# A change to a kernel

A Trainium2 kernel in raw Bass. Each change is traced through the code before it is run; then its result is given, and at the end why.

## The inputs

From the reference program:

~~~python
kernel_name = 'mk_sandwich_d1_jaxref_r8_7b5ef3'
~~~

The reference program's inputs, by name, type and shape:

~~~text
L0_attn_x: float32 [4, 512, 128]
L0_attn_Wq: float32 [128, 128]
L0_attn_bq: float32 [128]
L0_attn_Wk: float32 [128, 128]
L0_attn_bk: float32 [128]
L0_attn_Wv: float32 [128, 128]
L0_attn_bv: float32 [128]
L0_attn_Wo: float32 [128, 128]
L0_attn_bo: float32 [128]
L0_attn_rel_bias: float32 [32, 16]
L0_attn_W1: float32 [128, 128]
L0_attn_b1: float32 [128]
L0_attn_W2: float32 [128, 128]
L0_attn_b2: float32 [128]
L0_ffn_ln_scale: float32 [128]
L0_ffn_ln_bias: float32 [128]
L0_ffn_gate_w: float32 [8, 128]
L0_ffn_Wg: float32 [8, 128, 256]
L0_ffn_Wu: float32 [8, 128, 256]
L0_ffn_Wd: float32 [8, 256, 128]
L0_ffn_sWg: float32 [128, 256]
L0_ffn_sWu: float32 [128, 256]
L0_ffn_sWd: float32 [256, 128]
~~~

## The kernel

This version passes the check below. Parts that the changes do not touch are left out, as marked.

~~~python
from contextlib import ExitStack
import numpy as np
import concourse.bass as bass
from concourse import mybir
ALU = mybir.AluOpType
ACT = mybir.ActivationFunctionType
AX = mybir.AxisListType
F32 = mybir.dt.float32
F32R = mybir.dt.float32r
BF16 = mybir.dt.bfloat16
U32 = mybir.dt.uint32
P = 128
D = 128
NT = 16
NG = 4
HT = 4
G16 = 16
DH = 8
TL = 32
NPOS = G16 * TL
KT = 4
NE = 8
INTER = 256
NX = NE + 1
EPS = 1e-5
STACK = 48
MAXROW = 96
MW = NPOS + 12
NEAR = 1023
LAG_B = 4
PE_SLOT = {"abT": 1, "ff1": 3, "mt": 5, "ff2": 5, "wo": 10, "xfT": 16, "pv": 2}
ACT_SLOT = {"abT": 1, "ff1": 3, "u": 9, "xf": 13, "ab": 14, "pv": 15, "xfT": 16}
DVE_SLOT = {"permQ": 0, "permK": 1, "mt": 6, "z": 7, "rec": 7, "sf": 7, "mul": 7, "mf": 7, "att": 7, "nf": 9,
            "s1": 11, "y": 11, "m1": 11, "sa": 11, "v1": 11, "ma": 11, "n1": 13, "na": 13}
SCORE_BANK = [0, 1, 2] * 5 + [1]
LAG_C = 12
def build(nc, x, ident, wq, wk, wv, bq, bk, bvt, wo, bo, w1, b1, w2, b2, relb, onehot,
          lns, lnb, gate, iota8, wexp, out):
    n_step = NT + 4
    biasF = nc.dram_tensor("biasF", [16, 1024], F32, kind="Internal").ap()
    stackQ = nc.dram_tensor("stackQ", [6, DH, G16, NT * P], BF16, kind="Internal").ap()
    stackK = nc.dram_tensor("stackK", [6, DH, G16, NT * P], BF16, kind="Internal").ap()
    attD = nc.dram_tensor("attD", [NT, P, NPOS], F32, kind="Internal").ap()
    weightD = nc.dram_tensor("weightD", [NT, NE, P], F32, kind="Internal").ap()
    relD = nc.dram_tensor("relD", [NG, P, NPOS], F32, kind="Internal").ap()
    with ExitStack() as ctx:
        def sb(name, shape, dt=F32):
            return ctx.enter_context(nc.sbuf_tensor(name, shape, dt))
        def sem(name):
            return ctx.enter_context(nc.semaphore(name))
        bank = [ctx.enter_context(nc.psum_tensor(f"bank{n}", [P, 512], F32)) for n in range(8)]
        score_ps, scoreT_ps = [bank[0], bank[1], bank[5]], bank[2:4]
        pv_ps, m0_ps, m1_ps, m2_ps = bank[4:8]
        ident_s = sb("ident_s", [P, P])
        wq_s, wk_s, wv_s = sb("wq_s", [P, P]), sb("wk_s", [P, P]), sb("wv_s", [P, P])
        wo_s, w1_s, w2_s = sb("wo_s", [P, P]), sb("w1_s", [P, P]), sb("w2_s", [P, P])
        bq_s, bk_s, b1_s = sb("bq_s", [P, 1]), sb("bk_s", [P, 1]), sb("b1_s", [P, 1])
        lns_s, lnb_s = sb("lns_s", [P, 1]), sb("lnb_s", [P, 1])
        bv_s, bo_s, b2_s = sb("bv_s", [P, TL]), sb("bo_s", [P, D]), sb("b2_s", [P, D])
        gate_s, gates_s = sb("gate_s", [P, NE]), sb("gates_s", [P, NE])
        iota_s = sb("iota_s", [P, NE])
        relb_s = sb("relb_s", [32, 16])
        pad = sb("pad", [P, 96])
        mhalf = sb("mhalf", [P, NT])
        cb_s = sb("cb_s", [P, NE])
        wh = sb("wh", [P, NX, 768], F32R)
# ... lines 67 to 69 left out
        x1_s = sb("x1_s", [P, NT, D])
        va = sb("va", [P, NT, HT * KT, DH])
# ... lines 72 to 79 left out
        rs4 = sb("rs4", [P, 4])
        x0g = sb("x0g", [P, 4, D])
        arena = sb("arena", [P, 10752])
        x0T = arena[:, 0:512]
        qf = arena[:, 512:1536].rearrange("p (a x) -> p a x", a=2)
        rem = arena[:, 1536:2560].rearrange("p (a x) -> p a x", a=2)
        parts = arena[:, 2560:4096].bitcast(BF16).rearrange("p (a c x) -> p a c x", a=2, c=3)
        rawQ, rawK = (arena[0:STACK, 4096 + 2048 * n:6144 + 2048 * n].bitcast(BF16)
                      .rearrange("r (h g x) -> r h g x", h=2, g=G16) for n in range(2))
        toep = arena[:, 4096:4096 + 4 * MW].rearrange("p (j x) -> p j x", j=HT)
        vt4 = arena[:, 6400:6912].rearrange("p (h b d) -> p h b d", h=HT * KT, b=NG)
        rel_sb = arena[:, 6912:7424]
        onehot_s = arena[0:32, 7424:8448]
        f_sb = arena[0:16, 8448:9472]
        with nc.sbuf_tensor("wraw", [P, NX, 768], F32) as wraw:
            pass
        with ExitStack() as early:
            stQ = [early.enter_context(nc.sbuf_tensor(f"stQ{n}", [P, HT, NPOS], BF16)) for n in range(4)]
            stK = [early.enter_context(nc.sbuf_tensor(f"stK{n}", [P, HT, NPOS], BF16)) for n in range(4)]
# ... lines 99 to 103 left out
        E = arena[:, 0:4096].rearrange("p (r x) -> p r x", r=8)
# ... lines 105 to 139 left out
        W = arena[:, 5120:5248].rearrange("p (t e) -> p t e", t=NT)
        zs, ta, tb = (arena[:, 5248 + 16 * n:5264 + 16 * n] for n in range(3))
        wn = arena[:, 5312:5344].rearrange("p (r t) -> p r t", r=2)
        names = """pcst perm id_in x_in w_in w_att_in w_moe_in st0 mv0 ve0 pw0 ap0 x0b_done trT evT q_mm k_mm v_mm qf0 hi0 r0 mid0 lo0
            va0 stk_w f_mm f_ev f_w toep_in vt_done rel_mm rel_ev rel_w wh_done wl_done cst gs_done cb_mm cb_done zeros_done zerosq_done ones_done
            s_mm s_max mt_mm mt_hi mt_lo mx_in st_mm e_done pv_mm pv_ev at_w at_in vap_done
            rec_done mul_done att_done wo_mm y_done sa_done ma_done pa_done na_done ab_done abT_mm abT_ev abb_done
            ff1_mm ff1_ev ff2_mm z_done sf_done mf_done vf_done pf_done nf_done u_done x1_done s1_done m1_done v1_done
            p1_done n1_done rs1_done var1_done xf_done xfT_mm xfT_ev xhi_ev xlo_done lg_mm lg_ev
            r_chain r_exp r_pow W_done wT_mm wT_ev w_w wb_ones gu_mm sg_done hf_done hw_done hh_done
            hl_done y_mm yT_ev yT_mm acc_chain fin_st fin_pw fin_u fin_o out_w""".split()
        S = {n: sem(n) for n in names}
        stk_in = [sem(f"stk_in{n}") for n in range(2)]
        wb_in = [sem(f"wb_in{n}") for n in range(NX)]
        def after(e, name, val):
            if not (isinstance(val, int) and val <= 0):
                e.wait_ge(S[name], val)
        pads = iter(range(96))
        def settle(ve):
            place = next(pads)
            ve.memset(pad[:, place:place + 1], 0.0)
        def steps(e, body):
            for u in range(4):
                body(0, u, True)
            with e.Fori(1, NG) as i:
                for u in range(4):
                    body(i, u, False)
            for u in range(4):
                body(NG, u, True)
        def groups(e, body):
            body(0)
            with e.Fori(1, NG) as g:
                body(g)
        class Lag:
            def __init__(self, i, u, static, lag):
                q, r = divmod(u - lag, 4)
                self.r, self.par, self.q = r, r % 2, i + q
                self.t = 4 * self.q + r
                self.on = not static or 0 <= self.t < NT
        block = ctx.enter_context(nc.Block())
        @block.sync
        def _(sp):
            sp.dma_start(x_s[:], x.rearrange("(t p) d -> p t d", p=P)).then_inc(S["x_in"], 16)
            sp.dma_start(ident_s[:], ident).then_inc(S["id_in"], 16)
            for dst, src in ((wq_s, wq), (wk_s, wk), (wv_s, wv), (bq_s, bq), (bk_s, bk), (bv_s, bvt), (bo_s, bo)):
                sp.dma_start(dst[:], src).then_inc(S["w_in"], 16)
            sp.dma_start(relb_s[:], relb).then_inc(S["w_att_in"], 16)
            sp.dma_start(onehot_s, onehot).then_inc(S["w_att_in"], 16)
            for dst, src in ((wo_s, wo), (w1_s, w1), (b1_s, b1), (w2_s, w2), (b2_s, b2), (lns_s, lns), (lnb_s, lnb),
                             (gate_s, gate), (iota_s, iota8)):
                sp.dma_start(dst[:], src).then_inc(S["w_att_in"], 16)
            sp.dma_start(wraw[:], wexp).then_inc(S["w_moe_in"], 16)
            def write_parts(g):
                for a, dst in ((0, stackQ), (1, stackK)):
                    after(sp, "lo0", 2 * g + a + 1)
                    view = dst.rearrange("c d g x -> (d g) c x")[:, :, bass.ds(g * 512, 512)]
                    if a == 0:
                        sp.dma_start(view[:, 0:3, :], parts[:, 0, 0:1, :].to_broadcast([P, 3, 512])).then_inc(S["stk_w"], 16)
                        sp.dma_start(view[:, 3:5, :], parts[:, 0, 1:2, :].to_broadcast([P, 2, 512])).then_inc(S["stk_w"], 16)
                        sp.dma_start(view[:, 5:6, :], parts[:, 0, 2:3, :]).then_inc(S["stk_w"], 16)
                    else:
                        sp.dma_start(view[:, 0:3, :], parts[:, 1, 0:3, :]).then_inc(S["stk_w"], 16)
                        sp.dma_start(view[:, 3:5, :], parts[:, 1, 0:2, :]).then_inc(S["stk_w"], 16)
                        sp.dma_start(view[:, 5:6, :], parts[:, 1, 0:1, :]).then_inc(S["stk_w"], 16)
            groups(sp, write_parts)
            after(sp, "f_ev", 2)
            sp.dma_start(biasF, f_sb).then_inc(S["f_w"], 16)
            after(sp, "f_w", 16)
            def relative_windows(g):
                after(sp, "rel_mm", g)
                for g4 in range(4):
                    window = bass.AP(tensor=biasF.tensor, offset=biasF.offset + g4 + g * 4096,
                                     ap=[[G16, TL], [1024, HT], [1, MW]])
                    sp.dma_start(toep[32 * g4:32 * g4 + 32], window).then_inc(S["toep_in"], 16)
                after(sp, "rel_ev", g + 1)
                sp.dma_start(relD[bass.ds(g, 1)].rearrange("o p x -> (o p) x"), rel_sb).then_inc(S["rel_w"], 16)
            groups(sp, relative_windows)
            after(sp, "stk_w", 16 * 24)
            after(sp, "rel_w", 16 * NG)
            after(sp, "rel_mm", NG)
            def load(T):
                t = T.t
                after(sp, "perm", 2 * (t - 1))
                for dst, src in ((rawQ, stackQ), (rawK, stackK)):
                    sp.dma_start(dst[:, T.par], src.rearrange("c d g x -> (c d) g x")[:, :, bass.ds(t * P, P)]).then_inc(stk_in[T.par], 16)
            def body(i, u, static):
                T = Lag(i, u, static, 0)
                if T.on:
                    load(T)
                T = Lag(i, u, static, 2)
                if T.on:
                    after(sp, "mt_lo", T.t + 1)
                    for c in range(2):
                        sp.dma_start(stQ[T.r][MAXROW + c:MAXROW + c + 1], mxT[:, T.par, c, :]).then_inc(S["mx_in"], 16)
                T = Lag(i, u, static, 3)
                if T.on:
                    after(sp, "at_w", 16 * (T.t + 1))
                    base = attD.offset + T.t * (P * NPOS)
                    ap = [[TL, P], [TL * NPOS, HT], [1, TL]]
                    for c in (0, DH):
                        src = bass.AP(tensor=attD.tensor, offset=base + c * NPOS, ap=ap)
                        sp.dma_start(nd[:, T.par, c // DH, :], src).then_inc(S["at_in"], 16)
                    src = bass.AP(tensor=relD.tensor, offset=relD.offset + T.r * (P * NPOS) + T.q * (DH * NPOS), ap=ap)
                    sp.dma_start(nd[:, T.par, 2, :], src).then_inc(S["at_in"], 16)
# ... lines 244 to 248 left out
            def store_results(g):
                after(sp, "fin_o", g + 1)
                sp.dma_start(out_v[:, bass.ds(g * 4, 4), :], o_sb).then_inc(S["out_w"], 16)
            def group(g, tail):
                for n in range(1, NX):
                    if tail:
                        after(sp, "hw_done", 18 * (g - 1) + 2 * n + 2)
                    src = bass.AP(tensor=weightD.tensor, offset=weightD.offset + g * (4 * NE * P) + (n - 1) * P,
                                  ap=[[0, P], [NE * P, 4], [1, P]])
                    sp.dma_start(wb[:, n].rearrange("p (t x) -> p t x", t=4), src).then_inc(wb_in[n], 16)
                if tail:
                    store_results(g - 1)
# ... lines 261 to 266 left out
        def _(po):
            po.memset(mhalf[:], -0.5).then_inc(S["pcst"], 1)
            po.memset(vap[:, :, :, DH:], 1.0).then_inc(S["pcst"], 1)
            after(po, "w_in", 16 * 7)
            after(po, "pcst", 2)
            def normalised_input(g):
                after(po, "ve0", g + 1)
                po.tensor_tensor(rs4[:], ve4[:], mhalf[:, 0:4], ALU.pow).then_inc(S["pw0"], 1)
                after(po, "ap0", 4 * g + 4)
                with_bias = x0b[:, bass.ds(g * 4, 4), :]
                po.tensor_tensor(with_bias, x0g[:], bo_s[:].rearrange("p (o d) -> p o d", o=1).to_broadcast([P, 4, D]),
                                 ALU.add).then_inc(S["x0b_done"], 1)
            groups(po, normalised_input)
            for e in range(NX):
                after(po, "wh_done", e + 1)
                po.tensor_tensor(wl[:, e, :], wraw[:, e, :], wh[:, e, :].bitcast(F32), ALU.subtract).then_inc(S["wl_done"], 1)
                if e % 2 == 1 and e < 8:
                    g = e // 2
                    after(po, "va0", NG)
                    after(po, "rel_mm", g)
                    src = va[:].rearrange("p (b r) h d -> p r h b d", r=4)[:, g]
                    po.tensor_copy(vt4, src).then_inc(S["vt_done"], 1)
            after(po, "wl_done", NX)
            after(po, "vt_done", NG)
            for n in range(4):
                po.memset(stK[n][:], 0.0).then_inc(S["zeros_done"], 1)
            after(po, "zeros_done", 4)
            for n in range(4):
                po.memset(stK[n][MAXROW:MAXROW + 2], 1.0).then_inc(S["ones_done"], 1)
            after(po, "ones_done", 4)
            def body(i, u, static):
                T = Lag(i, u, static, 1)
                if T.on:
                    after(po, "pv_mm", 4 * (T.t - 1))
                    po.tensor_copy(vap[:, T.par, :, 0:DH], va[:, bass.ds(T.t, 1)].rearrange("p o h d -> p (o h) d")).then_inc(S["vap_done"], 1)
                F = Lag(i, u, static, 4)
                A = Lag(i, u, static, 3)
                if F.on:
                    after(po, "vf_done", F.t + 1)
                    po.tensor_tensor(rsf[:], vfe[:], mhalf[:, 0:1], ALU.pow).then_inc(S["pf_done"], 1)
                    after(po, "u_done", F.t + 1)
                    po.tensor_tensor(x1_s[:, bass.ds(F.t, 1), :].rearrange("p o d -> p (o d)"), uu[:],
                                     x_s[:, bass.ds(F.t, 1), :].rearrange("p o d -> p (o d)"), ALU.add).then_inc(S["x1_done"], 1)
                if F.on:
                    after(po, "v1_done", F.t + 1)
                    po.tensor_tensor(rst[:], v1e[:], mhalf[:, 0:1], ALU.pow).then_inc(S["p1_done"], 1)
                if A.on:
                    after(po, "ma_done", A.t + 1)
                    po.tensor_tensor(rsa[:], mva[:, 1:2], mhalf[:, 0:1], ALU.pow).then_inc(S["pa_done"], 1)
                if F.on:
                    after(po, "xfT_ev", F.t + 1)
                    po.tensor_tensor(xlo[:, bass.ds(F.t * P, P)], x0b[:, bass.ds(F.t, 1), :].rearrange("p o d -> p (o d)"), xhi[:, bass.ds(F.t * P, P)].bitcast(F32),
                                     ALU.subtract).then_inc(S["xlo_done"], 1)
                if A.on:
                    after(po, "ab_done", A.t + 1)
                    po.tensor_tensor(abb2[:, A.par], ab[:], b2_s[:], ALU.add).then_inc(S["abb_done"], 1)
            after(po, "w_att_in", 16 * 11)
            steps(po, body)
            after(po, "r_chain", 3)
            po.tensor_tensor(tb, ta, mhalf[:], ALU.pow).then_inc(S["r_pow"], 1)
            def low_parts(g, n):
                for h in range(2):
                    after(po, "hh_done", 18 * g + 2 * n + h + 1)
                    po.tensor_tensor(hl[:, n % 3, h], hw[:, h], hh[:, n % 3, h].bitcast(F32), ALU.subtract).then_inc(S["hl_done"], 1)
            def rescale(g):
                after(po, "fin_st", g + 1)
                po.tensor_tensor(rs4[:], ve4[:], mhalf[:, 0:4], ALU.pow).then_inc(S["fin_pw"], 1)
            def add_x1(g):
                after(po, "fin_u", 4 * g + 4)
                after(po, "out_w", 16 * g)
                po.tensor_tensor(o_sb, lnu, x1_s[:, bass.ds(g * 4, 4), :], ALU.add).then_inc(S["fin_o"], 1)
            def group(g, tail):
                for n in range(NX):
                    low_parts(g, n)
                    if tail and n == 4:
                        rescale(g - 1)
                    if tail and n == 6:
                        add_x1(g - 1)
# ... lines 345 to 350 left out
        def _(ve):
            ve.memset(pv_ps[:], 0.0).then_inc(S["cst"], 1)
            after(ve, "x_in", 16)
            after(ve, "w_in", 16 * 7)
            def split_inputs(g):
                settle(ve)
                for k in range(4):
                    ve.bn_stats(st6[:, k, :], x_s[:, bass.ds(g * 4 + k, 1), :].rearrange("p o d -> p (o d)")).then_inc(S["st0"], 1)
                after(ve, "st0", 4 * g + 4)
                settle(ve)
                for k in range(4):
                    ve.bn_aggr(mv4[:, k, :], st6[:, k, :]).then_inc(S["mv0"], 1)
                after(ve, "mv0", 4 * g + 4)
                ve.tensor_scalar(ve4[:], mv4[:, :, 1], EPS, None, ALU.add).then_inc(S["ve0"], 1)
                after(ve, "pw0", g + 1)
                after(ve, "x0b_done", g)
                after(ve, "trT", g)
                for k in range(4):
                    ve.tensor_scalar(x0g[:, k], x_s[:, bass.ds(g * 4 + k, 1), :].rearrange("p o d -> p (o d)"),
                                     mv4[:, k, 0:1], rs4[:, k:k + 1], ALU.subtract, ALU.mult).then_inc(S["ap0"], 1)
                for a in range(2):
                    after(ve, "qf0", 4 * g + 2 * a + 2)
                    ve.tensor_tensor(rem[:, a], qf[:, a], parts[:, a, 0], ALU.subtract).then_inc(S["r0"], 1)
                    after(ve, "r0", 2 * g + a + 1)
                    ve.tensor_copy(parts[:, a, 1], rem[:, a]).then_inc(S["mid0"], 1)
                    after(ve, "mid0", 2 * g + a + 1)
                    ve.tensor_tensor(parts[:, a, 2], rem[:, a], parts[:, a, 1], ALU.subtract).then_inc(S["lo0"], 1)
                after(ve, "v_mm", g + 1)
                for kt in range(KT):
                    ve.tensor_tensor(
                        va[:, bass.ds(g * 4, 4), kt::KT, :].rearrange("p t h d -> p (t h) d"),
                        m2_ps[:].rearrange("p (h k d) -> p h k d", h=16, k=KT)[:, :, kt, :],
                        bv_s[:, 8 * kt:8 * kt + 8].rearrange("p (o d) -> p o d", o=1).to_broadcast([P, 16, 8]),
                        ALU.add).then_inc(S["va0"], 1)
            groups(ve, split_inputs)
            after(ve, "w_att_in", 16 * 11)
            ve.tensor_scalar(gates_s[:], gate_s[:], lns_s[:], None, ALU.mult).then_inc(S["gs_done"], 1)
            after(ve, "cb_mm", 1)
            ve.tensor_copy(cb_s[:], m1_ps[:, 0:NE]).then_inc(S["cb_done"], 1)
            for e in range(NX):
                after(ve, "w_moe_in", 16)
                ve.tensor_copy(wh[:, e, :], wraw[:, e, :]).then_inc(S["wh_done"], 1)
            def body(i, u, static):
                L = Lag(i, u, static, 0)
                C = Lag(i, u, static, 1)
                A = Lag(i, u, static, 3)
                F = Lag(i, u, static, 4)
                for k in range(16):
# ... lines 399 to 405 left out
                    B = Lag(i, u, static, 0 if k >= LAG_B else 1)
# ... lines 407 to 483 left out
            def link(ins):
                links[0] += 1
                ins.then_inc(S["r_chain"], 1)
                ve.wait_ge(S["r_chain"], links[0])
            def bc(v):
                return v.rearrange("p (t o) -> p t o", o=1).to_broadcast([P, NT, NE])
# ... lines 490 to 519 left out
            def hidden(g, n):
                for h in range(2):
                    f = 18 * g + 2 * n + h
                    after(ve, "sg_done", f + 1)
                    after(ve, "hw_done", f - 1)
                    ve.tensor_tensor(hf[:, h], sg[:, h], bank[2 * h + 1][:], ALU.mult).then_inc(S["hf_done"], 1)
                    after(ve, "hf_done", f + 1)
                    after(ve, "hl_done", f - 1)
                    if n > 0:
                        ve.wait_ge(wb_in[n], 16 * (g + 1))
                    ve.tensor_tensor(hw[:, h], hf[:, h], wb[:, n], ALU.mult).then_inc(S["hw_done"], 1)
            y_ps = m1_ps[:].rearrange("p (t d) -> p t d", t=4)
            def statistics(g):
                after(ve, "yT_mm", g + 1)
                settle(ve)
                for k in range(4):
                    ve.bn_stats(st6[:, k, :], y_ps[:, k]).then_inc(S["acc_chain"], 1)
                after(ve, "acc_chain", 8 * g + 4)
                settle(ve)
                for k in range(4):
                    ve.bn_aggr(mv4[:, k, :], st6[:, k, :]).then_inc(S["acc_chain"], 1)
                after(ve, "acc_chain", 8 * g + 8)
                ve.tensor_scalar(ve4[:], mv4[:, :, 1], EPS, None, ALU.add).then_inc(S["fin_st"], 1)
            def normalise(g):
                after(ve, "fin_pw", g + 1)
                after(ve, "fin_o", g)
                for k in range(4):
                    ve.tensor_scalar(lnu[:, k], y_ps[:, k], mv4[:, k, 0:1], rs4[:, k:k + 1],
                                     ALU.subtract, ALU.mult).then_inc(S["fin_u"], 1)
            def group(g, tail):
                for n in range(NX):
                    hidden(g, n)
                    if tail and n == 3:
                        statistics(g - 1)
                    if tail and n == 5:
                        normalise(g - 1)
# ... lines 556 to 560 left out
        @block.scalar
        def _(ac):
            after(ac, "w_in", 16 * 7)
            def project_inputs(g):
                after(ac, "trT", g + 1)
                after(ac, "v_mm", g)
                ac.activation(x0T, m0_ps[:], ACT.Copy).then_inc(S["evT"], 1)
                for a, (psq, bias) in enumerate(((bank[0], bq_s), (bank[1], bk_s))):
                    after(ac, "q_mm", 2 * g + a + 1)
                    after(ac, "stk_w", 96 * g)
                    after(ac, "lo0", 2 * g)
                    ac.activation(qf[:, a], psq[:], ACT.Identity, bias=bias[:]).then_inc(S["qf0"], 1)
                    ac.activation(parts[:, a, 0], psq[:], ACT.Identity, bias=bias[:]).then_inc(S["qf0"], 1)
            groups(ac, project_inputs)
            for h in range(2):
                after(ac, "f_mm", h + 1)
                ac.activation(f_sb[:, 512 * h:512 * h + 512], bank[h][0:16, :], ACT.Copy).then_inc(S["f_ev"], 1)
            def relative_evacuation(g):
                after(ac, "rel_mm", g + 1)
                after(ac, "rel_w", 16 * g)
                ac.activation(rel_sb.rearrange("p (g l) -> p l g", g=G16),
                              pv_ps[:, ::-1].rearrange("p (l g) -> p l g", l=TL), ACT.Copy).then_inc(S["rel_ev"], 1)
            groups(ac, relative_evacuation)
            def body(i, u, static):
                A = Lag(i, u, static, 3)
                F = Lag(i, u, static, 4)
                V = Lag(i, u, static, 2)
                for k in range(17):
                    T = Lag(i, u, static, 1 if k >= LAG_C else 2)
                    c = (k - LAG_C) % 16
                    if k < 16 and T.on:
                        after(ac, "st_mm", 16 * T.t + c + 1)
                        after(ac, "pv_mm", 4 * T.t + c // 4 - 1)
                        ac.activation(E[:, c % 8], scoreT_ps[k % 2][:], ACT.Exp).then_inc(S["e_done"], 1)
                    if k == ACT_SLOT["abT"] and F.on:
                        after(ac, "abT_mm", F.t + 1)
                        ac.activation(abT[:], m2_ps[:, 0:P], ACT.Copy).then_inc(S["abT_ev"], 1)
                    if k == ACT_SLOT["ff1"] and F.on:
                        after(ac, "ff1_mm", F.t + 1)
                        ac.activation(ff1[:], m2_ps[:, 0:P], ACT.Identity, bias=b1_s[:]).then_inc(S["ff1_ev"], 1)
                    if k == ACT_SLOT["u"] and F.on:
                        after(ac, "nf_done", F.t + 1)
                        ac.activation(uu[:], zf[:], ACT.Identity, bias=nbf[:], scale=rsf[:]).then_inc(S["u_done"], 1)
                    if k == ACT_SLOT["xf"] and F.on:
                        after(ac, "n1_done", F.t + 1)
                        ac.activation(xf[:], x1_s[:, bass.ds(F.t, 1), :].rearrange("p o d -> p (o d)"), ACT.Identity,
                                      bias=nb1[:], scale=rst[:]).then_inc(S["xf_done"], 1)
                    if k == ACT_SLOT["ab"] and A.on:
                        after(ac, "na_done", A.t + 1)
                        ac.activation(ab[:], ya[:], ACT.Identity, bias=nba[:], scale=rsa[:]).then_inc(S["ab_done"], 1)
                    if k == ACT_SLOT["pv"] and V.on:
                        after(ac, "pv_mm", 4 * V.t + 4)
                        after(ac, "at_w", 16 * V.t)
                        ac.activation(pv_sb[:].rearrange("p g l -> p (g l)"), pv_ps[:], ACT.Copy).then_inc(S["pv_ev"], 1)
                        after(ac, "pv_ev", V.t + 1)
                        ac.dma_start(attD[bass.ds(V.t, 1)].rearrange("o p x -> (o p) x"),
                                     pv_sb[:].rearrange("p g l -> p (g l)")).then_inc(S["at_w"], 16)
                    if k == ACT_SLOT["xfT"] and F.on:
                        after(ac, "xfT_mm", F.t + 1)
                        ac.activation(xhi[:, bass.ds(F.t * P, P)], m2_ps[:, 0:P], ACT.Copy).then_inc(S["xhi_ev"], 1)
                        ac.activation(x0b[:, bass.ds(F.t, 1), :].rearrange("p o d -> p (o d)"), m2_ps[:, 0:P],
                                      ACT.Copy).then_inc(S["xfT_ev"], 1)
            after(ac, "w_att_in", 16 * 11)
            steps(ac, body)
            after(ac, "r_chain", 8)
            ac.activation(el, lsh, ACT.Exp).then_inc(S["r_exp"], 1)
            ac.activation(em, msh, ACT.Exp).then_inc(S["r_exp"], 1)
            after(ac, "wT_mm", 1)
            ac.activation(wT_s, m2_ps[:, 0:P], ACT.Copy).then_inc(S["wT_ev"], 1)
            def sums_out(g):
                after(ac, "y_mm", 9 * g + 9)
                after(ac, "yT_mm", g)
                ac.activation(yT_s, pv_ps[:], ACT.Copy).then_inc(S["yT_ev"], 1)
            def group(g, tail):
                for n in range(NX):
# ... lines 636 to 640 left out
                    for h in range(2):
                        f = 18 * g + 2 * n + h
                        after(ac, "hw_done", f + 1)
                        after(ac, "y_mm", 9 * g + n - 2)
                        ac.activation(hh[:, n % 3, h], hw[:, h], ACT.Copy).then_inc(S["hh_done"], 1)
                    if tail and n == 1:
                        sums_out(g - 1)
# ... lines 648 to 652 left out
        def _(pe):
            after(pe, "id_in", 16)
            after(pe, "w_in", 16 * 7)
            def transpose_and_project(g):
                after(pe, "ap0", 4 * g + 4)
                after(pe, "evT", g)
                for k in range(4):
                    tr = pe.transpose(m0_ps[:, k * P:(k + 1) * P], x0g[:, k], ident_s[:])
                tr.then_inc(S["trT"], 1)
                after(pe, "evT", g + 1)
                after(pe, "qf0", 4 * g)
                pe.matmul(bank[0][:], wq_s[:], x0T, start=True, stop=True).then_inc(S["q_mm"], 1)
                pe.matmul(bank[1][:], wk_s[:], x0T, start=True, stop=True).then_inc(S["q_mm"], 1)
                after(pe, "va0", 4 * g)
                for h in range(16):
                    for g4 in range(4):
                        mm = pe.matmul(m2_ps[32 * g4:32 * g4 + 32, TL * h:TL * h + 32], x0T[:, TL * h:TL * h + 32],
                                       wv_s[:, 32 * g4:32 * g4 + 32], start=True, stop=True)
                mm.then_inc(S["v_mm"], 1)
            groups(pe, transpose_and_project)
            after(pe, "w_att_in", 16 * 11)
            after(pe, "qf0", 16)
            for h in range(2):
                pe.matmul(bank[h][0:16, :], relb_s[:], onehot_s[:, 512 * h:512 * h + 512], start=True, stop=True).then_inc(S["f_mm"], 1)
            after(pe, "va0", 16)
            pe.matmul(m1_ps[:, 0:NE], lnb_s[:].to_broadcast([P, P]), gate_s[:], start=True, stop=True).then_inc(S["cb_mm"], 1)
            after(pe, "cst", 1)
            def relative_products(g):
                after(pe, "vt_done", g + 1)
                after(pe, "toep_in", 64 * g + 64)
                after(pe, "rel_ev", g)
                for kt in range(KT):
                    for j in range(HT):
                        mm = pe.matmul(pv_ps[32 * j:32 * j + 32, :], vt4[:, KT * j + kt].rearrange("p b d -> p (b d)"),
                                       toep[:, j, 4 * kt:4 * kt + NPOS], start=(kt == 0), stop=(kt == KT - 1))
                mm.then_inc(S["rel_mm"], 1)
            groups(pe, relative_products)
            after(pe, "rel_ev", NG)
            after(pe, "f_ev", 2)
            after(pe, "cb_done", 1)
            def body(i, u, static):
                M = Lag(i, u, static, 1)
                A = Lag(i, u, static, 3)
                F = Lag(i, u, static, 4)
                for k in range(17):
                    if k == PE_SLOT["mt"] and M.on:
                        after(pe, "s_max", 16 * M.t + 16)
                        after(pe, "y_done", M.t - 2)
                        pe.transpose(m1_ps[0:16, 0:P], nmx[:, M.par], ident_s[:]).then_inc(S["mt_mm"], 1)
                    if k == PE_SLOT["abT"] and F.on:
                        after(pe, "ab_done", F.t + 1)
# ... lines 704 to 724 left out
                    B = Lag(i, u, static, 0 if k >= LAG_B else 1)
# ... lines 726 to 733 left out
                    T = Lag(i, u, static, 1 if k >= LAG_C else 2)
# ... lines 735 to 742 left out
                    if k % 4 == PE_SLOT["pv"]:
                        V = Lag(i, u, static, 2)
# ... lines 745 to 764 left out
            def gate_up(g, n):
                e = order[n]
                xh, xl = xhi[:, bass.ds(g * 512, 512)], xlo[:, bass.ds(g * 512, 512)]
                for h in range(2):
                    after(pe, "hf_done", 18 * g + 2 * n + h - 1)
                    for b in range(2):
                        c = 256 * b + 128 * h
                        pe.matmul(bank[2 * h + b][:], wh[:, e, c:c + P], xl, start=True, stop=False)
                        pe.matmul(bank[2 * h + b][:], wl[:, e, c:c + P], xh, start=False, stop=False)
                        mm = pe.matmul(bank[2 * h + b][:], wh[:, e, c:c + P], xh, start=False, stop=True)
                    mm.then_inc(S["gu_mm"], 1)
            def down(g, n):
                e = order[n]
                after(pe, "hl_done", 18 * g + 2 * n + 2)
                if n == 0:
                    after(pe, "yT_ev", g)
                for h in range(2):
                    w = slice(512 + 128 * h, 640 + 128 * h)
                    pe.matmul(pv_ps[:], wh[:, e, w], hl[:, n % 3, h], start=(n == 0 and h == 0), stop=False)
                    pe.matmul(pv_ps[:], wl[:, e, w], hh[:, n % 3, h], start=False, stop=False)
                    mm = pe.matmul(pv_ps[:], wh[:, e, w], hh[:, n % 3, h], start=False, stop=(n == NX - 1 and h == 1))
                mm.then_inc(S["y_mm"], 1)
            def sums_back(g):
                after(pe, "yT_ev", g + 1)
                after(pe, "fin_u", 4 * g)
                for k in range(4):
                    tr = pe.transpose(m1_ps[:, k * P:(k + 1) * P], yT_s[:, k * P:(k + 1) * P], ident_s[:])
                tr.then_inc(S["yT_mm"], 1)
            def group(g, tail):
                for n in range(NX):
                    gate_up(g, n)
                    if not tail and n == 0:
                        after(pe, "W_done", 1)
                        pe.transpose(m2_ps[:, 0:P], W.rearrange("p t e -> p (t e)"), ident_s[:]).then_inc(S["wT_mm"], 1)
                    if n >= 2:
                        down(g, n - 2)
                    elif tail:
                        down(g - 1, n + NX - 2)
                    if tail and n == 2:
                        sums_back(g - 1)
# ... lines 805 to 810 left out
def first_distances():
    return [0, 1, 2, 3, 4, 5, 6, 7, 8, 12, 16, 23, 32, 46, 64, 91]
def kernel(**inp):
# ... lines 814 to 816 left out
    A = {k[len("L0_attn_"):]: v for k, v in a.items() if k.startswith("L0_attn_")}
    M = {k[len("L0_ffn_"):]: v for k, v in a.items() if k.startswith("L0_ffn_")}
    def by_feature(w):
        return w.reshape((G16, DH) + w.shape[1:]).swapaxes(0, 1).reshape(w.shape)
    def by_quadrant(w):
        return w.reshape(w.shape[:-1] + (KT, 4, DH)).swapaxes(-3, -2).reshape(w.shape)
# ... lines 823 to 830 left out
    onehot = np.zeros((32, 1024), np.float32)
    onehot[bucket, np.arange(NEAR)] = 1.0
    def rows(v):
        return np.broadcast_to(v[None, :], (P, v.size))
# ... lines 835 to 846 left out
    for name, v in arrays.items():
        feeds["in_" + name] = np.ascontiguousarray(v)
        aps.append(nc.dram_tensor("in_" + name, v.shape, mybir.dt.from_np(v.dtype), kind="ExternalInput").ap())
    out = nc.dram_tensor("out_x", [NT * P, D], F32, kind="ExternalOutput").ap()
# ... lines 851 to 854 left out
~~~

## The check

Each version is built for the chip and then run in the instruction-level simulator with its race detector on. The run must end, and the outputs must be finite and agree with the reference within bounds. A version can fail by a data race, a semaphore race, a deadlock, NaN or inf, wrong values, a read of memory that it has not written, or a refusal by the build. The simulator fills memory that was never written with NaN and refuses most reads of bytes that still belong to an earlier tile.

## Change 1, to the kernel above

~~~diff
--- before.py
+++ after.py
@@ -80,17 +80,16 @@
         rs4 = sb("rs4", [P, 4])
         x0g = sb("x0g", [P, 4, D])
         arena = sb("arena", [P, 10752])
-        x0T = arena[:, 0:512]
-        qf = arena[:, 512:1536].rearrange("p (a x) -> p a x", a=2)
-        rem = arena[:, 1536:2560].rearrange("p (a x) -> p a x", a=2)
-        parts = arena[:, 2560:4096].bitcast(BF16).rearrange("p (a c x) -> p a c x", a=2, c=3)
+        x0T = x1_s[:].rearrange("p t d -> p (t d)")
+        onehot_s, f_sb = arena[0:32, 0:1024], arena[0:16, 1024:2048]
+        qf = arena[:, 0:1024].rearrange("p (a x) -> p a x", a=2)
+        rem = arena[:, 1024:2048].rearrange("p (a x) -> p a x", a=2)
+        parts = arena[:, 2048:3584].bitcast(BF16).rearrange("p (a c x) -> p a c x", a=2, c=3)
+        rel_sb = arena[:, 3584:4096]
         rawQ, rawK = (arena[0:STACK, 4096 + 2048 * n:6144 + 2048 * n].bitcast(BF16)
                       .rearrange("r (h g x) -> r h g x", h=2, g=G16) for n in range(2))
-        toep = arena[:, 4096:4096 + 4 * MW].rearrange("p (j x) -> p j x", j=HT)
-        vt4 = arena[:, 6400:6912].rearrange("p (h b d) -> p h b d", h=HT * KT, b=NG)
-        rel_sb = arena[:, 6912:7424]
-        onehot_s = arena[0:32, 7424:8448]
-        f_sb = arena[0:16, 8448:9472]
+        toep = [arena[:, 4096 + HT * MW * n:4096 + HT * MW * (n + 1)].rearrange("p (j x) -> p j x", j=HT) for n in range(2)]
+        vt4 = [arena[:, 9728 + 512 * n:10240 + 512 * n].rearrange("p (h b d) -> p h b d", h=HT * KT, b=NG) for n in range(2)]
         with nc.sbuf_tensor("wraw", [P, NX, 768], F32) as wraw:
             pass
         with ExitStack() as early:
@@ -140,8 +139,8 @@
         W = arena[:, 5120:5248].rearrange("p (t e) -> p t e", t=NT)
         zs, ta, tb = (arena[:, 5248 + 16 * n:5264 + 16 * n] for n in range(3))
         wn = arena[:, 5312:5344].rearrange("p (r t) -> p r t", r=2)
-        names = """pcst perm id_in x_in w_in w_att_in w_moe_in st0 mv0 ve0 pw0 ap0 x0b_done trT evT q_mm k_mm v_mm qf0 hi0 r0 mid0 lo0
-            va0 stk_w f_mm f_ev f_w toep_in vt_done rel_mm rel_ev rel_w wh_done wl_done cst gs_done cb_mm cb_done zeros_done zerosq_done ones_done
+        names = """pcst perm id_in x_in w_in rb_in w_att_in w_moe_in st0 mv0 ve0 pw0 ap0 x0b_done trT evT q_mm k_mm v_mm qf0 hi0 r0 mid0 lo0
+            va0 stk_w f_mm f_ev f_w vt_done rel_mm rel_ev rel_w wh_done wl_done cst gs_done cb_mm cb_done zeros_done zerosq_done ones_done
             s_mm s_max mt_mm mt_hi mt_lo mx_in st_mm e_done pv_mm pv_ev at_w at_in vap_done
             rec_done mul_done att_done wo_mm y_done sa_done ma_done pa_done na_done ab_done abT_mm abT_ev abb_done
             ff1_mm ff1_ev ff2_mm z_done sf_done mf_done vf_done pf_done nf_done u_done x1_done s1_done m1_done v1_done
@@ -150,6 +149,7 @@
             hl_done y_mm yT_ev yT_mm acc_chain fin_st fin_pw fin_u fin_o out_w""".split()
         S = {n: sem(n) for n in names}
         stk_in = [sem(f"stk_in{n}") for n in range(2)]
+        toep_in = [sem(f"toep_in{n}") for n in range(2)]
         wb_in = [sem(f"wb_in{n}") for n in range(NX)]
         def after(e, name, val):
             if not (isinstance(val, int) and val <= 0):
@@ -181,18 +181,29 @@
         def _(sp):
             sp.dma_start(x_s[:], x.rearrange("(t p) d -> p t d", p=P)).then_inc(S["x_in"], 16)
             sp.dma_start(ident_s[:], ident).then_inc(S["id_in"], 16)
+            sp.dma_start(relb_s[:], relb).then_inc(S["rb_in"], 16)
+            sp.dma_start(onehot_s, onehot).then_inc(S["rb_in"], 16)
             for dst, src in ((wq_s, wq), (wk_s, wk), (wv_s, wv), (bq_s, bq), (bk_s, bk), (bv_s, bvt), (bo_s, bo)):
                 sp.dma_start(dst[:], src).then_inc(S["w_in"], 16)
-            sp.dma_start(relb_s[:], relb).then_inc(S["w_att_in"], 16)
-            sp.dma_start(onehot_s, onehot).then_inc(S["w_att_in"], 16)
             for dst, src in ((wo_s, wo), (w1_s, w1), (b1_s, b1), (w2_s, w2), (b2_s, b2), (lns_s, lns), (lnb_s, lnb),
                              (gate_s, gate), (iota_s, iota8)):
                 sp.dma_start(dst[:], src).then_inc(S["w_att_in"], 16)
             sp.dma_start(wraw[:], wexp).then_inc(S["w_moe_in"], 16)
-            def write_parts(g):
+            after(sp, "f_ev", 2)
+            sp.dma_start(biasF, f_sb).then_inc(S["f_w"], 16)
+            after(sp, "f_w", 16)
+            def relative_windows(g):
+                after(sp, "rel_mm", g - 1)
+                for g4 in range(4):
+                    window = bass.AP(tensor=biasF.tensor, offset=biasF.offset + g4 + g * 4096,
+                                     ap=[[G16, TL], [1024, HT], [1, MW]])
+                    sp.dma_start(toep[g % 2][32 * g4:32 * g4 + 32], window).then_inc(toep_in[g % 2], 16)
+            for g in range(2):
+                relative_windows(g)
+            for g in range(NG):
                 for a, dst in ((0, stackQ), (1, stackK)):
                     after(sp, "lo0", 2 * g + a + 1)
-                    view = dst.rearrange("c d g x -> (d g) c x")[:, :, bass.ds(g * 512, 512)]
+                    view = dst.rearrange("c d g x -> (d g) c x")[:, :, g * 512:g * 512 + 512]
                     if a == 0:
                         sp.dma_start(view[:, 0:3, :], parts[:, 0, 0:1, :].to_broadcast([P, 3, 512])).then_inc(S["stk_w"], 16)
                         sp.dma_start(view[:, 3:5, :], parts[:, 0, 1:2, :].to_broadcast([P, 2, 512])).then_inc(S["stk_w"], 16)
@@ -201,19 +212,10 @@
                         sp.dma_start(view[:, 0:3, :], parts[:, 1, 0:3, :]).then_inc(S["stk_w"], 16)
                         sp.dma_start(view[:, 3:5, :], parts[:, 1, 0:2, :]).then_inc(S["stk_w"], 16)
                         sp.dma_start(view[:, 5:6, :], parts[:, 1, 0:1, :]).then_inc(S["stk_w"], 16)
-            groups(sp, write_parts)
-            after(sp, "f_ev", 2)
-            sp.dma_start(biasF, f_sb).then_inc(S["f_w"], 16)
-            after(sp, "f_w", 16)
-            def relative_windows(g):
-                after(sp, "rel_mm", g)
-                for g4 in range(4):
-                    window = bass.AP(tensor=biasF.tensor, offset=biasF.offset + g4 + g * 4096,
-                                     ap=[[G16, TL], [1024, HT], [1, MW]])
-                    sp.dma_start(toep[32 * g4:32 * g4 + 32], window).then_inc(S["toep_in"], 16)
                 after(sp, "rel_ev", g + 1)
-                sp.dma_start(relD[bass.ds(g, 1)].rearrange("o p x -> (o p) x"), rel_sb).then_inc(S["rel_w"], 16)
-            groups(sp, relative_windows)
+                sp.dma_start(relD[g], rel_sb).then_inc(S["rel_w"], 16)
+                if g + 2 < NG:
+                    relative_windows(g + 2)
             after(sp, "stk_w", 16 * 24)
             after(sp, "rel_w", 16 * NG)
             after(sp, "rel_mm", NG)
@@ -277,15 +279,17 @@
                 po.tensor_tensor(with_bias, x0g[:], bo_s[:].rearrange("p (o d) -> p o d", o=1).to_broadcast([P, 4, D]),
                                  ALU.add).then_inc(S["x0b_done"], 1)
             groups(po, normalised_input)
+            def values_together(g):
+                after(po, "rel_mm", g - 1)
+                po.tensor_copy(vt4[g % 2], va[:].rearrange("p (b r) h d -> p r h b d", r=4)[:, g]).then_inc(S["vt_done"], 1)
+            after(po, "va0", 4 * NG)
+            for g in range(2):
+                values_together(g)
             for e in range(NX):
-                after(po, "wh_done", e + 1)
+                after(po, "wh_done", e // 2 + 1)
                 po.tensor_tensor(wl[:, e, :], wraw[:, e, :], wh[:, e, :].bitcast(F32), ALU.subtract).then_inc(S["wl_done"], 1)
-                if e % 2 == 1 and e < 8:
-                    g = e // 2
-                    after(po, "va0", NG)
-                    after(po, "rel_mm", g)
-                    src = va[:].rearrange("p (b r) h d -> p r h b d", r=4)[:, g]
-                    po.tensor_copy(vt4, src).then_inc(S["vt_done"], 1)
+                if e in (1, 3):
+                    values_together(e // 2 + 2)
             after(po, "wl_done", NX)
             after(po, "vt_done", NG)
             for n in range(4):
@@ -320,7 +324,7 @@
                 if A.on:
                     after(po, "ab_done", A.t + 1)
                     po.tensor_tensor(abb2[:, A.par], ab[:], b2_s[:], ALU.add).then_inc(S["abb_done"], 1)
-            after(po, "w_att_in", 16 * 11)
+            after(po, "w_att_in", 16 * 9)
             steps(po, body)
             after(po, "r_chain", 3)
             po.tensor_tensor(tb, ta, mhalf[:], ALU.pow).then_inc(S["r_pow"], 1)
@@ -352,7 +356,7 @@
             ve.memset(pv_ps[:], 0.0).then_inc(S["cst"], 1)
             after(ve, "x_in", 16)
             after(ve, "w_in", 16 * 7)
-            def split_inputs(g):
+            def normalise_inputs(g):
                 settle(ve)
                 for k in range(4):
                     ve.bn_stats(st6[:, k, :], x_s[:, bass.ds(g * 4 + k, 1), :].rearrange("p o d -> p (o d)")).then_inc(S["st0"], 1)
@@ -368,6 +372,25 @@
                 for k in range(4):
                     ve.tensor_scalar(x0g[:, k], x_s[:, bass.ds(g * 4 + k, 1), :].rearrange("p o d -> p (o d)"),
                                      mv4[:, k, 0:1], rs4[:, k:k + 1], ALU.subtract, ALU.mult).then_inc(S["ap0"], 1)
+            def add_value_bias(g):
+                after(ve, "v_mm", g + 1)
+                for kt in range(KT):
+                    ve.tensor_tensor(
+                        va[:, bass.ds(g * 4, 4), kt::KT, :].rearrange("p t h d -> p (t h) d"),
+                        m2_ps[:].rearrange("p (h k d) -> p h k d", h=16, k=KT)[:, :, kt, :],
+                        bv_s[:, 8 * kt:8 * kt + 8].rearrange("p (o d) -> p o d", o=1).to_broadcast([P, 16, 8]),
+                        ALU.add).then_inc(S["va0"], 1)
+            normalise_inputs(0)
+            with ve.Fori(1, NG) as g:
+                normalise_inputs(g)
+                add_value_bias(g - 1)
+            add_value_bias(NG - 1)
+            after(ve, "w_att_in", 16 * 9)
+            ve.tensor_scalar(gates_s[:], gate_s[:], lns_s[:], None, ALU.mult).then_inc(S["gs_done"], 1)
+            after(ve, "cb_mm", 1)
+            ve.tensor_copy(cb_s[:], m1_ps[:, 0:NE]).then_inc(S["cb_done"], 1)
+            after(ve, "f_w", 16)
+            for g in range(NG):
                 for a in range(2):
                     after(ve, "qf0", 4 * g + 2 * a + 2)
                     ve.tensor_tensor(rem[:, a], qf[:, a], parts[:, a, 0], ALU.subtract).then_inc(S["r0"], 1)
@@ -375,21 +398,9 @@
                     ve.tensor_copy(parts[:, a, 1], rem[:, a]).then_inc(S["mid0"], 1)
                     after(ve, "mid0", 2 * g + a + 1)
                     ve.tensor_tensor(parts[:, a, 2], rem[:, a], parts[:, a, 1], ALU.subtract).then_inc(S["lo0"], 1)
-                after(ve, "v_mm", g + 1)
-                for kt in range(KT):
-                    ve.tensor_tensor(
-                        va[:, bass.ds(g * 4, 4), kt::KT, :].rearrange("p t h d -> p (t h) d"),
-                        m2_ps[:].rearrange("p (h k d) -> p h k d", h=16, k=KT)[:, :, kt, :],
-                        bv_s[:, 8 * kt:8 * kt + 8].rearrange("p (o d) -> p o d", o=1).to_broadcast([P, 16, 8]),
-                        ALU.add).then_inc(S["va0"], 1)
-            groups(ve, split_inputs)
-            after(ve, "w_att_in", 16 * 11)
-            ve.tensor_scalar(gates_s[:], gate_s[:], lns_s[:], None, ALU.mult).then_inc(S["gs_done"], 1)
-            after(ve, "cb_mm", 1)
-            ve.tensor_copy(cb_s[:], m1_ps[:, 0:NE]).then_inc(S["cb_done"], 1)
-            for e in range(NX):
                 after(ve, "w_moe_in", 16)
-                ve.tensor_copy(wh[:, e, :], wraw[:, e, :]).then_inc(S["wh_done"], 1)
+                ve.tensor_copy(wh[:, 2 * g:2 * g + 2, :], wraw[:, 2 * g:2 * g + 2, :]).then_inc(S["wh_done"], 1)
+            ve.tensor_copy(wh[:, NE, :], wraw[:, NE, :]).then_inc(S["wh_done"], 1)
             def body(i, u, static):
                 L = Lag(i, u, static, 0)
                 C = Lag(i, u, static, 1)
@@ -561,26 +572,24 @@
         @block.scalar
         def _(ac):
             after(ac, "w_in", 16 * 7)
-            def project_inputs(g):
+            for h in range(2):
+                after(ac, "f_mm", h + 1)
+                ac.activation(f_sb[:, 512 * h:512 * h + 512], bank[h][0:16, :], ACT.Copy).then_inc(S["f_ev"], 1)
+            def transposes_out(g):
                 after(ac, "trT", g + 1)
-                after(ac, "v_mm", g)
-                ac.activation(x0T, m0_ps[:], ACT.Copy).then_inc(S["evT"], 1)
+                ac.activation(x0T[:, bass.ds(g * 512, 512)], m0_ps[:], ACT.Copy).then_inc(S["evT"], 1)
+            groups(ac, transposes_out)
+            for g in range(NG):
                 for a, (psq, bias) in enumerate(((bank[0], bq_s), (bank[1], bk_s))):
                     after(ac, "q_mm", 2 * g + a + 1)
                     after(ac, "stk_w", 96 * g)
                     after(ac, "lo0", 2 * g)
                     ac.activation(qf[:, a], psq[:], ACT.Identity, bias=bias[:]).then_inc(S["qf0"], 1)
                     ac.activation(parts[:, a, 0], psq[:], ACT.Identity, bias=bias[:]).then_inc(S["qf0"], 1)
-            groups(ac, project_inputs)
-            for h in range(2):
-                after(ac, "f_mm", h + 1)
-                ac.activation(f_sb[:, 512 * h:512 * h + 512], bank[h][0:16, :], ACT.Copy).then_inc(S["f_ev"], 1)
-            def relative_evacuation(g):
                 after(ac, "rel_mm", g + 1)
                 after(ac, "rel_w", 16 * g)
                 ac.activation(rel_sb.rearrange("p (g l) -> p l g", g=G16),
                               pv_ps[:, ::-1].rearrange("p (l g) -> p l g", l=TL), ACT.Copy).then_inc(S["rel_ev"], 1)
-            groups(ac, relative_evacuation)
             def body(i, u, static):
                 A = Lag(i, u, static, 3)
                 F = Lag(i, u, static, 4)
@@ -620,7 +629,7 @@
                         ac.activation(xhi[:, bass.ds(F.t * P, P)], m2_ps[:, 0:P], ACT.Copy).then_inc(S["xhi_ev"], 1)
                         ac.activation(x0b[:, bass.ds(F.t, 1), :].rearrange("p o d -> p (o d)"), m2_ps[:, 0:P],
                                       ACT.Copy).then_inc(S["xfT_ev"], 1)
-            after(ac, "w_att_in", 16 * 11)
+            after(ac, "w_att_in", 16 * 9)
             steps(ac, body)
             after(ac, "r_chain", 8)
             ac.activation(el, lsh, ACT.Exp).then_inc(S["r_exp"], 1)
@@ -653,6 +662,9 @@
         def _(pe):
             after(pe, "id_in", 16)
             after(pe, "w_in", 16 * 7)
+            after(pe, "rb_in", 32)
+            for h in range(2):
+                pe.matmul(bank[h][0:16, :], relb_s[:], onehot_s[:, 512 * h:512 * h + 512], start=True, stop=True).then_inc(S["f_mm"], 1)
             def transpose_and_project(g):
                 after(pe, "ap0", 4 * g + 4)
                 after(pe, "evT", g)
@@ -660,35 +672,32 @@
                     tr = pe.transpose(m0_ps[:, k * P:(k + 1) * P], x0g[:, k], ident_s[:])
                 tr.then_inc(S["trT"], 1)
                 after(pe, "evT", g + 1)
-                after(pe, "qf0", 4 * g)
-                pe.matmul(bank[0][:], wq_s[:], x0T, start=True, stop=True).then_inc(S["q_mm"], 1)
-                pe.matmul(bank[1][:], wk_s[:], x0T, start=True, stop=True).then_inc(S["q_mm"], 1)
                 after(pe, "va0", 4 * g)
                 for h in range(16):
                     for g4 in range(4):
-                        mm = pe.matmul(m2_ps[32 * g4:32 * g4 + 32, TL * h:TL * h + 32], x0T[:, TL * h:TL * h + 32],
+                        mm = pe.matmul(m2_ps[32 * g4:32 * g4 + 32, TL * h:TL * h + 32], x0T[:, bass.ds(g * 512 + TL * h, TL)],
                                        wv_s[:, 32 * g4:32 * g4 + 32], start=True, stop=True)
                 mm.then_inc(S["v_mm"], 1)
             groups(pe, transpose_and_project)
-            after(pe, "w_att_in", 16 * 11)
-            after(pe, "qf0", 16)
-            for h in range(2):
-                pe.matmul(bank[h][0:16, :], relb_s[:], onehot_s[:, 512 * h:512 * h + 512], start=True, stop=True).then_inc(S["f_mm"], 1)
-            after(pe, "va0", 16)
+            after(pe, "w_att_in", 16 * 9)
             pe.matmul(m1_ps[:, 0:NE], lnb_s[:].to_broadcast([P, P]), gate_s[:], start=True, stop=True).then_inc(S["cb_mm"], 1)
             after(pe, "cst", 1)
-            def relative_products(g):
+            after(pe, "f_ev", 2)
+            for g in range(NG):
+                after(pe, "qf0", 4 * g)
+                for psq, w in ((bank[0], wq_s), (bank[1], wk_s)):
+                    pe.matmul(psq[:], w[:], x0T[:, 512 * g:512 * g + 512], start=True, stop=True).then_inc(S["q_mm"], 1)
                 after(pe, "vt_done", g + 1)
-                after(pe, "toep_in", 64 * g + 64)
+                pe.wait_ge(toep_in[g % 2], 64 * (g // 2 + 1))
                 after(pe, "rel_ev", g)
                 for kt in range(KT):
                     for j in range(HT):
-                        mm = pe.matmul(pv_ps[32 * j:32 * j + 32, :], vt4[:, KT * j + kt].rearrange("p b d -> p (b d)"),
-                                       toep[:, j, 4 * kt:4 * kt + NPOS], start=(kt == 0), stop=(kt == KT - 1))
+                        mm = pe.matmul(pv_ps[32 * j:32 * j + 32, :], vt4[g % 2][:, KT * j + kt].rearrange("p b d -> p (b d)"),
+                                       toep[g % 2][:, j, 4 * kt:4 * kt + NPOS], start=(kt == 0), stop=(kt == KT - 1))
                 mm.then_inc(S["rel_mm"], 1)
-            groups(pe, relative_products)
+            after(pe, "va0", 4 * NG)
+            after(pe, "qf0", 4 * NG)
             after(pe, "rel_ev", NG)
-            after(pe, "f_ev", 2)
             after(pe, "cb_done", 1)
             def body(i, u, static):
                 M = Lag(i, u, static, 1)
~~~

### Trace

1. Hunks in order.
- Arena map: `x0T` becomes all of `x1_s` (2048 columns). `onehot_s` is at 0:1024, `f_sb` 1024:2048, `qf` 0:1024, `rem` 1024:2048, `parts` 2048:3584 and `rel_sb` 3584:4096. There are two `toep` and two `vt4` buffers.
- Semaphores: `rb_in` is added and `toep_in` becomes a list of two.
- SP: bias inputs load early, `biasF` is written first, and windows, parts and `relD` interleave in one static loop.
- Pool: `values_together` moves ahead, and the `wh_done` wait becomes `e // 2 + 1`.
- DVE: `split_inputs` is divided into normalise, value bias and a later split loop. `wh` is copied in pairs.
- ACT: `f_ev` comes first, then four transposes out, then q/k and relative evacuation per g.
- PE: the f matmuls come first, and q/k matmuls join the relative products.
- `w_att_in` counts go from 11 to 9.

2. Arena sizes. MW = 512 + 12 = 524, so a `toep` is 4·524 = 2096 columns: 4096:6192 and 6192:8288. The `vt4` buffers are 9728:10240 and 10240:10752, ending exactly at the arena's width. `parts` is 1536 fp32 columns = 3072 BF16 = 2·3·512. Nothing alive at once overlaps here except the intended reuses, taken next. `arena` itself does not grow, so no space sum is needed.

3. Does `qf` overwrite `onehot_s` too early? PE waits `rb_in` 32 (two DMAs, 32 the full total), then issues the two f matmuls with `f_mm`. ACT waits `f_mm` 1 and 2 before writing `f_sb`, and writes `qf` far later on the same queue. Both readers of `onehot_s` are complete. Closed by `after(ac, "f_mm", h + 1)`.

4. Does `rem` overwrite `f_sb` while its DMA reads it? SP waits `f_ev` 2 and sends `biasF` with `f_w`. DVE has `after(ve, "f_w", 16)` before the first `rem` write, and 16 is the one DMA's full count. The windows of `biasF` also follow SP's own `f_w` wait.

5. Banks 0 and 1. The f matmuls write them and ACT evacuates. The q/k loop starts after `after(pe, "f_ev", 2)`. For g=1, `qf0` 4 means that both readings of both banks are done; for g=3 the value is 12. Every bank write has its reader's wait.

6. `x0T` in `x1_s`. ACT writes slice g after `trT` g+1. PE waits `evT` g+1 before the v matmuls of group g, so by the q/k loop all four are in. The removed ACT wait on `v_mm` g guarded the old single 512-column buffer; slices are now disjoint. `m0_ps` is still guarded by `after(pe, "evT", g)`. When does Pool write `x1_s`? At F, after `vf_done` and `u_done`, which depend on attention results, hence on SP's loads after `rel_mm` 4, by which time PE has passed all q/k matmuls. The new lhsT `x0T[:, bass.ds(g * 512 + TL * h, TL)]` has a register offset. The kernel already uses such slices as moving operands; as a stationary operand the Trainium skill does not say that it is forbidden. Element alignment holds at 4 bytes, and 32 columns fill a 32-partition output. This one remains an open builder point, not a fault.

7. DVE's first loop. Trip 0: normalise(0). Trip g=1: normalise waits `trT` 1 and `x0b_done` 1, then value bias(0) waits `v_mm` 1. PE group 1 needs `ap0` 8, `evT` 1, `evT` 2, then `va0` 4, which DVE supplies after `ap0` 8 without needing `v_mm` 2. Trip 3: value bias(2), then after the loop bias(3) on `v_mm` 4. No cycle. `m2_ps` is rewritten only after `va0` 4g. `mv4` and `rs4`: Pool rewrites `rs4` only after its preceding trip's `ap0` wait. `settle` is traced four times as before, within the 96 pads.

8. Ordering of `cb`: DVE waits `w_att_in` 144 = 9·16, matching the nine listed DMAs, then `cb_mm`, which PE issues after its fourth group. That group needs `va0` 12 only, already done before bias(3). No deadlock. Bank 6 has no earlier writer in the printed lines.

9. The combined loop, g=0. PE: q, k, then `vt_done` 1, `toep_in[0]` 64, product into `pv_ps`. ACT: `qf0` 1..4, then `rel_mm` 1, `rel_ev` 1. DVE: `qf0` 2 and 4, giving `lo0` 2, then `wh_done` 1. SP: parts on `lo0` 1 and 2, `rel_ev` 1, `relD[0]`, then windows(2) on `rel_mm` 1.
g=1. PE: `qf0` 4, q/k, `vt_done` 2, `toep_in[1]` 64, `rel_ev` 1. ACT: `q_mm` 3, `stk_w` 96, `lo0` 2, then `rel_mm` 2 and `rel_w` 16.
g=2: `vt_done` 3 comes from Pool after `wl` 0 and 1 (`wh_done` 1) and `rel_mm` 1. `toep_in[0]` 128 comes from windows(2).
g=3: `vt_done` 4 needs `wh_done` 2 and `rel_mm` 2; `toep_in[1]` 128 needs windows(3), after `rel_ev` 2. SP ends without issuing more windows. Each wait points to something earlier in the cycle order, so it runs out cleanly.

10. Are the doubled buffers safe? Windows(2) overwrite `toep[0]` after `rel_mm` 1, which ends product 0; `values_together(2)` overwrites `vt4[0]` after the same. MATMULs complete in program order, so the increment on the last covers the product. On each `toep_in`, the second set starts only after PE has consumed 64, so 64 cannot be met by mixed DMAs. That is the case the Trainium skill's DMA page warns of, for two in-flight DMAs on one semaphore, and here it does not arise.

11. `parts` against its DMAs. DVE's mid write for g follows `qf0` 4g+2, and ACT gave that after `stk_w` 96g, the full six DMAs per group. `qf` for g is written after `lo0` 2g. `rel_sb` is rewritten after `rel_w` 16g. Chained DVE reads wait on `r0` and `mid0`.

12. `wh_done` now reaches 5: four pairs plus `wh[:, NE]`. Pool's e=8 waits 5, e=7 waits 4, e=1 waits 1; each covers its slice. Could an unprinted line still wait for 9? Parts of PE's and DVE's bodies are left out, so this cannot be settled; the printed waits fit.

13. Main loop reuse. `E` (0:4096) now lies over `rel_sb` and `parts`. ACT's exps follow `st_mm`, whose scores need SP's loads after `stk_w` 384 and `rel_w` 64. `rawQ`/`rawK` (4096:8192) over `toep` are guarded by `after(sp, "rel_mm", NG)`. Other arena views in omitted lines are not judged. `stK` clearing still follows `wl_done` 9 and so the last read of `wraw`.

14. Weighing. The riskiest new access is the overlay of `rem` on `f_sb`, closed by `after(ve, "f_w", 16)`; next is the second `toep` buffer, closed by the `rel_mm` g−1 wait. No fault was found in the printed lines. What remains is the register-offset stationary operand and any hidden wait on `wh_done`. The forecast is a pass.

Verdict before the run: it passes the check (chance of passing: 82 in 100).

### Result

The version was refused by the build.

~~~text
AssertionError: a register-held lhsT / LDWEIGHTS address is not supported with float32 operands
  line 661, in build: @block.tensor
  line 681, in _: groups(pe, transpose_and_project)
  line 172, in groups: body(g)
  line 678, in transpose_and_project: mm = pe.matmul(m2_ps[32 * g4:32 * g4 + 32, TL * h:TL * h + 32], x0T[:, bass.ds(g * 512 + TL * h, TL)],
~~~

## Trying a fix

The build refuses a register-held float32 lhsT at line 678, reached from line 681, `groups(pe, transpose_and_project)`, and line 172, `body(g)`. `groups` runs `body(0)` with a Python integer, then trips 1 to 3 inside `e.Fori(1, NG)`, where `g` is a register. The change replaced the fixed `x0T[:, TL * h:TL * h + 32]` by `x0T[:, bass.ds(g * 512 + TL * h, TL)]`, so the stationary address became register-held. Step 6 noticed this and left it open. A repair must make that start an integer while the four 512-column slices survive for the later q/k matmuls. Unrolling this one PE loop does that; swapping the operands would transpose the product, and a fixed copy would need another buffer and wait. No other printed lhsT takes a float32 register offset.

~~~diff
--- before.py
+++ after.py
@@ -679,5 +679,6 @@
                                        wv_s[:, 32 * g4:32 * g4 + 32], start=True, stop=True)
                 mm.then_inc(S["v_mm"], 1)
-            groups(pe, transpose_and_project)
+            for g in range(NG):
+                transpose_and_project(g)
             after(pe, "w_att_in", 16 * 9)
             pe.matmul(m1_ps[:, 0:NE], lnb_s[:].to_broadcast([P, P]), gate_s[:], start=True, stop=True).then_inc(S["cb_mm"], 1)
~~~

With `g` an integer from 0 to 3, every `x0T` slice is static, as in the `body(0)` form, and the largest ends at column 2048. The waits `ap0` 16, `evT` 4 and `va0` 12 and all increments keep their values, so ACT, Pool and DVE may keep their own loops. PE carries more instructions, with no new memory. What remains is a fault hidden by the refusal, such as a left-out wait on `wh_done` 9 or a left-out arena view. Chance of passing: 85 in 100.

The patched version passed the check.

The run confirms that an integer `g` removes the refusal and that the rest of the change passes; the patched version was not run on a chip. It cures the fault and keeps each wait and count of the change. Only PE's rolled loop goes, for more instructions. "another buffer" overstates the fixed copy's price: in the printed arena views, columns 3584:4096 are unused until `rel_sb` is first written, so the copy would need a view and a wait but no new memory. The forecast's worry about left-out lines was a guess, which the run did not bear out.

## Why change 1 failed

The deciding rule is the builder's own: a float32 stationary operand must start at an address known when the program is built. It comes from the message, and no printed line states it. Before the change the value matmul was protected by its single 512-column `x0T`: each group overwrote the same columns, so the slice did not depend on `g`, even inside the register loop.

On a chip. The build refuses this version, so no program exists and nothing reaches a chip.

The trace in hindsight. Step 6 went wrong. It found the exact operand, then took the lack of a known prohibition as permission, adding that such slices already serve "as moving operands". That is evidence about rhs, not lhsT. Step 14 kept the operand as a leftover and ranked the `rem` overlay as the riskiest access.

The printed code gave a warning, though not the rule itself. The printed float32 stationary operands inside register loops had fixed addresses, for example the old `x0T[:, TL * h:TL * h + 32]` and the old `vt4[:, KT * j + kt]`. An offset by group such as `xhi[:, bass.ds(g * 512, 512)]` stands on a moving operand, likely with a register `g`, since the loop that calls it is left out. The new operand was the first printed exception, at a place where the g loop stayed in `groups`.

Step 8's claim that PE's fourth group "needs `va0` 12 only" is also false: it waits on `ap0` 16 and on `evT` 3 and 4 as well. No deadlock follows from that, and the patched version passed with the same waits.

To carry over. When a change turns a fixed matmul lhsT slice into a `bass.ds` slice inside a `Fori` body, check its dtype: with float32 operands the builder refuses a register-held stationary address, and a register-held moving operand elsewhere is no precedent.
